# A change to a kernel

A Trainium2 kernel in raw Bass. Each change is traced through the code before it is run; then its result is given, and at the end why.

## The inputs

From the reference program:

~~~python
kernel_name = 'mk_hybrid_d1_jaxref_r4_5c9068'
~~~

The reference program's inputs, by name, type and shape:

~~~text
L0_attn_a_x: float32 [4, 1024, 256]
L0_attn_a_ln_gamma: float32 [256]
L0_attn_a_ln_beta: float32 [256]
L0_attn_a_w_qkv: float32 [256, 768]
L0_attn_a_b_qkv: float32 [768]
L0_attn_a_w_out: float32 [256, 256]
L0_attn_a_b_out: float32 [256]
L0_attn_b_Wk: float32 [64, 256]
L0_attn_b_Wv: float32 [64, 256]
L0_attn_b_Wq: float32 [64, 256]
L0_attn_b_Wo: float32 [256, 64]
L0_attn_b_ckw: float32 [64, 4]
L0_attn_b_ckb: float32 [64]
L0_attn_b_cvw: float32 [64, 4]
L0_attn_b_cvb: float32 [64]
L0_attn_b_cqw: float32 [64, 4]
L0_attn_b_cqb: float32 [64]
L0_attn_b_mW1: float32 [64, 64]
L0_attn_b_mW2: float32 [64, 64]
L0_attn_b_aW: float32 [64, 256]
L0_attn_b_ab: float32 [64]
L0_attn_b_eW: float32 [64, 256]
L0_attn_b_eb: float32 [64]
L0_attn_b_tW: float32 [64, 256]
L0_attn_b_tb: float32 [64]
L0_attn_b_norm_g: float32 [256]
L0_attn_b_gW: float32 [256, 256]
L0_attn_b_gb: float32 [256]
L0_ffn_weight: float32 [256, 256]
~~~

## The kernel

This version passes the check below. Parts that the changes do not touch are left out, as marked.

~~~python
from collections import namedtuple
from contextlib import ExitStack
import numpy as np
import concourse.bass as bass
from concourse import mybir
ALU = mybir.AluOpType
ACT = mybir.ActivationFunctionType
AX = mybir.AxisListType
F32 = mybir.dt.float32
F32R = mybir.dt.float32r
P = 128
B, T, C = 4, 1024, 256
TOK = B * T
H, HD = 16, 16
CH = C // P
CHUNK = 512
NCH = TOK // CHUNK
TPC = CHUNK // P
NT = TOK // P
# ... lines 20 to 23 left out
        self.eng, self.sem, self.base, self.k = eng, sem, 0, 0
# ... lines 25 to 34 left out
NCOLS = 20
# ... lines 36 to 39 left out
def moments(dve, steps, src, stats, mv, ready, passed):
# ... lines 41 to 45 left out
    for i in range(n):
        ins = dve.bn_aggr(mv[:, i, :], stats[:, i, :])
    ins.then_inc(ready, 1)
def normalise(dve, src, mv, rstd, dst, ready):
    n = src.shape[1]
    for i in range(n):
        ins = dve.tensor_scalar(dst[:, i, :], src[:, i, :], mv[:, i, 0:1], rstd[:, i:i + 1], ALU.subtract, ALU.mult)
    ins.then_inc(ready, 1)
# ... lines 54 to 60 left out
def inverse_deviation(pool, steps, var, const, tmp, rstd, ready):
    steps.did(pool.tensor_tensor(tmp, var, scalar(const, S_LN_EPS, tmp.shape), ALU.add))
    steps.settle()
    pool.tensor_tensor(rstd, tmp, scalar(const, S_MINUS_HALF, rstd.shape), ALU.pow).then_inc(ready, 1)
# ... lines 65 to 73 left out
HP = GH // 2
# ... lines 75 to 87 left out
def load_stacks(sp, qk_parts, stacks, g, slot):
    for qk, stack, part in ((0, stacks["q"], Q_PART), (1, stacks["k"], K_PART)):
        src = qk_parts[qk, bass.ds(g * CG, CG)].rearrange("(hp par d) a t -> par d a hp t", par=2, d=HD)
        for par, base in enumerate(BASES):
            for i in range(PAIRS):
                sp.dma_start(stack[slot][base + i * HD:base + (i + 1) * HD], src[par][:, part[i]]).then_inc(stacks["loaded"][slot], 16)
def project(nc, cols, rows, const, w, qk_parts, stacks, v_all, x_all, heads):
    with ExitStack() as ctx:
# ... lines 96 to 99 left out
        def sem(name):
            sems.append(nc.alloc_semaphore("p1_" + name))
            return sems[-1]
# ... lines 103 to 107 left out
        stats, mv = sb("stats", [P, NCH, TPC, 6]), sb("mv", [P, NCH, TPC, 2])
        ln_mul, ln_add = sb("ln_mul", [P, 2]), sb("ln_add", [P, 2])
        tmp, rstd = sb("var_eps", [P, NCH, 2, TPC]), sb("rstd", [P, NCH, 2, TPC])
        shift, gain = sb("shift", [P, NCH, TPC]), sb("gain", [P, NCH, TPC])
# ... lines 112 to 114 left out
        ps_t = ctx.enter_context(nc.psum_tensor("ps_t", [P, CH, CHUNK], F32))
# ... lines 116 to 124 left out
        own, passed, var_ready, rstd_ready, sums_ready = map(sem, ("vector_steps", "passed", "variance", "rstd", "gain_and_shift"))
# ... lines 126 to 128 left out
        x_c = w["x"].rearrange("(n i p) c -> n p i c", i=TPC, p=P)
# ... lines 130 to 132 left out
        def _(sp):
            for n in range(NCH):
                sp.dma_start(x_all[:, tiles(n)], x_c[n]).then_inc(x_in[n], 16)
# ... lines 136 to 161 left out
        def _(pool):
            made = Steps(pool, consts)
            steps = Steps(pool, pool_own)
            ident, i2 = const["ident"], const["ident2"]
            for tile, value in ((ident[:], 0.0), (ones[:], 1.0), (ln_mul[:, 0:1], 1.0), (ln_mul[:, 1:2], 1.0 + LN_EPS),
# ... lines 167 to 171 left out
            made.did(pool.affine_select(out=ident[:], in_=ident[:], compare_op=ALU.not_equal, fill=1.0, base=0,
                                        pattern=[[-1, P]], channel_multiplier=1))
            made.did(pool.memset(const["zeros"][:], 0.0))
            def deviation(n):
                pool.wait_ge(var_ready, n + 1)
                v = mv[:, n, :, 1].unsqueeze(1).to_broadcast([P, 2, TPC])
# ... lines 178 to 182 left out
                pool.tensor_tensor(rstd[:, n], tmp[:, n], scalar(const, S_MINUS_HALF, [P, 2, TPC]), ALU.pow).then_inc(rstd_ready, 1)
                pool.wait_ge(rstd_ready, n + 1)
                pool.tensor_tensor(gain[:, n], rstd[:, n, 0], scalar(const, S_ONE, [P, TPC]), ALU.add).then_inc(sums_ready, 1)
                steps.did(pool.tensor_tensor(tmp[:, n, 0], mv[:, n, :, 0], rstd[:, n, 0], ALU.mult))
                steps.settle()
                pool.tensor_tensor(shift[:, n], scalar(const, S_ZERO, [P, TPC]), tmp[:, n, 0], ALU.subtract).then_inc(sums_ready, 1)
# ... lines 189 to 200 left out
            for lo in (0, HALF):
                part = slice(lo, lo + HALF)
                made.did(pool.affine_select(out=i2[part], in_=i2[part], compare_op=ALU.not_equal, fill=1.0, base=0,
# ... lines 204 to 216 left out
        def _(dve):
            steps, ternary = Steps(dve, own), Steps(dve, ternary_steps)
            def norm(n):
                dve.wait_ge(x_in[n], 16)
                moments(dve, steps, x_all[:, tiles(n)], stats[:, n], mv[:, n], var_ready, passed)
            def put_h(n):
# ... lines 223 to 225 left out
                normalise(dve, x_all[:, tiles(n)], mv[:, n], rstd[:, n, 1], h[n % 2], h_ready)
            def lower_weights():
                dve.wait_ge(vec_in, 16)
                dve.wait_ge(consts, 11)
                for c in range(CH):
                    dve.tensor_scalar(beta[:, c], ones[:], cols[:, COL_BETA + c:COL_BETA + c + 1], None, ALU.mult).then_inc(beta_ready, 1)
                for c in range(CH):
                    dve.wait_ge(whi_ready, c + 1)
                    dve.scalar_tensor_tensor(out=r32(wq_lo[:, c]), in0=wq[:, c], scalar=cols[:, COL_GAMMA + c:COL_GAMMA + c + 1],
# ... lines 235 to 241 left out
            def column_bias():
                dve.wait_ge(col_bias, 1)
                dve.tensor_tensor(cols[:, COL_BQK:COL_BQK + 4], cols[:, COL_BQK:COL_BQK + 4], ps_v[:, 0, 1, 0:4], ALU.add).then_inc(col_biased, 1)
# ... lines 245 to 249 left out
            def left(n, j):
                dve.wait_ge(hi_ready, 4 * n + j + 1)
                dve.scalar_tensor_tensor(out=r32(parts[:, n % 2, j, 1]), in0=ps_qk[:, j], scalar=cols[:, COL_BQK + j:COL_BQK + j + 1],
# ... lines 253 to 301 left out
        def _(act):
            act.dma_start(cols[:], w["cols"]).then_inc(vec_in, 16)
# ... lines 304 to 312 left out
            def plus_y(n):
                act.wait_ge(sums_ready, 2 * n + 2)
                act.wait_ge(h_ready, n + 1)
                for i in range(TPC):
                    at = x_all[:, TPC * n + i]
                    ins = act.activation(at, at, ACT.Identity, bias=shift[:, n, i:i + 1], scale=gain[:, n, i:i + 1])
                ins.then_inc(x_taken, 1)
            def splits(n):
                for j in range(4):
# ... lines 322 to 324 left out
                    act.activation(r32(parts[:, n % 2, j, 0]), ps_qk[:, j], ACT.Identity,
                                   bias=cols[:, COL_BQK + j:COL_BQK + j + 1]).then_inc(hi_ready, 1)
# ... lines 327 to 330 left out
            for c in range(CH):
                act.activation(r32(wq_hi[:, c]), wq[:, c], ACT.Identity, scale=cols[:, COL_GAMMA + c:COL_GAMMA + c + 1]).then_inc(whi_ready, 1)
# ... lines 333 to 342 left out
        def _(pe):
            def transposes(n):
# ... lines 345 to 347 left out
                for c in range(CH):
                    for i in range(TPC):
                        ins = pe.transpose(ps_t[:, c, i * P:(i + 1) * P], h[n % 2][:, i, c * P:(c + 1) * P], const["ident"][:])
# ... lines 351 to 420 left out
def attend(nc, rows, const, x_all, qk_parts, stacks, v_all, oT, inverse, heads):
    with ExitStack() as ctx:
        def sb(name, shape, dt=F32):
            return ctx.enter_context(nc.sbuf_tensor(name, shape, dt))
        def sem(name):
            return ctx.enter_context(nc.semaphore("p2_" + name))
# ... lines 427 to 436 left out
        ps_o = ctx.enter_context(nc.psum_tensor("ps_o", [P, CHUNK], F32))
# ... lines 438 to 441 left out
        neg_rows = nc.dram_tensor("neg_rows", (QC, 32, P), F32).ap()
# ... lines 443 to 452 left out
        def _(sp):
            def place_max(g, slot, qc):
# ... lines 455 to 458 left out
                rows_of = neg_rows[qc].rearrange("(a hp par t) q -> par a hp (t q)", a=2, hp=HP, par=2)
                for par, base in enumerate(BASES):
                    sp.dma_start(q_st[slot][base + MROW:base + ROWS, :, qc * CHUNK:(qc + 1) * CHUNK], rows_of[par]).then_inc(m_in[qc], 16)
# ... lines 462 to 581 left out
        def _(pe):
# ... lines 583 to 615 left out
            def weigh_last(g, u, qc, kt, half, first):
                if kt:
                    weigh(g, u, qc, kt - 1, half)
                elif qc:
                    weigh(g, u, 0, KT - 1, half)
                elif not first:
# ... lines 622 to 654 left out
HALF = 64
LO, HI = slice(0, HALF), slice(HALF, P)
MC = 128
NM = T // MC
SMALL_C, SMALL_E, SMALL_AB, SMALL_F, SMALL_THETA, SMALL_K2 = range(6)
HALO = 3
Mix = namedtuple("Mix", ("on_sync on_gpsimd on_scalar on_vector on_tensor keys_stored scans_stored terms_stored last_terms memory_terms scan_steps mean_ready aqb_ready kq_ready pre sig_ea sig_t vT kce zT hT G aqb kv_c q_c zT_lo eta keep ab C_ z hid ps_p ps_t ps_a states_zeroed th_ready f_ready gates_ready gate_ready th_taken hT_ready gate_taken g_ready kv_taken"))
Remember = namedtuple("Remember", "on_sync on_gpsimd on_scalar on_vector on_tensor")
def mix(ctx, nc, const, cols, oT, inverse, heads, x_all, gate_all, mem, states):
    def sb(name, shape, dt=F32):
        return ctx.enter_context(nc.sbuf_tensor("p3_" + name, shape, dt))
    def sem(name):
        return ctx.enter_context(nc.semaphore("p3_" + name))
# ... lines 668 to 671 left out
    hT, zT, zT_lo = two("hT", [P, CH, CHUNK]), two("zT", [P, CH, CHUNK]), sb("zT_lo", [P, CH, CHUNK])
    z, hid = sb("z", [P, TPC, C]), sb("hid", [P, TPC, C])
    stats, mv = sb("stats", [P, 2, 2, TPC, 6]), sb("mv", [P, 2, 2, TPC, 2])
    rstd, tmp = sb("rstd", [P, 2, 2, TPC]), sb("tmp", [P, 2, 2, TPC])
# ... lines 676 to 687 left out
    ps_a = ctx.enter_context(nc.psum_tensor("p3_a", [P, 2, 2, C], F32))
    ps_t = ctx.enter_context(nc.psum_tensor("p3_t", [P, CH, CHUNK], F32))
    ps_p = ctx.enter_context(nc.psum_tensor("p3_p", [P, 4, CHUNK], F32))
# ... lines 691 to 702 left out
    states_zeroed, zTlo_ready, last_taken = sem("states_zeroed"), sem("zT_lo"), sem("last_columns")
# ... lines 704 to 742 left out
        for it in ITERATIONS:
# ... lines 744 to 797 left out
    def on_gpsimd(pool):
# ... lines 799 to 808 left out
        for before, _, _, part in convolutions:
            pool.memset(before[0][part, 0:HALO], 0.0).then_inc(zeros_set, 1)
        def deviation(n, k, var_ready, ready):
            pool.wait_ge(var_ready, n + 1)
            inverse_deviation(pool, steps, mv[:, n % 2, k, :, 1], const, tmp[:, n % 2, k], rstd[:, n % 2, k], ready)
# ... lines 814 to 817 left out
        for it in ITERATIONS:
# ... lines 819 to 830 left out
    def on_scalar(act, first_sigmoids, first_a_squares, first_e_squares):
        def project_copies(n):
            s = n % 2
            theta_b = cols[HI, COL_THETA_B:COL_THETA_B + 1]
# ... lines 835 to 847 left out
            act.activation(sig_ea[:], ps_p[:, 2], ACT.Sigmoid, bias=cols[:, COL_GATE_B:COL_GATE_B + 1]).then_inc(p_taken, 1)
            act.wait_ge(sig_ready, 2 * n + 1)
            act.activation(sig_t[HI], sig_t[HI], ACT.Sigmoid).then_inc(sig_ready, 1)
        def oldest_taps(n):
            s = n % 2
            act.wait_ge(p_taken, 3 * n + 2)
            if s:
                for before, _, _, part in convolutions:
                    act.activation(before[1][part, 0:HALO], before[0][part, CHUNK:], ACT.Copy).then_inc(halo_set, 1)
# ... lines 857 to 861 left out
            for before, after, col, part in convolutions:
                act.activation(after[s][part], before[s][part, 0:CHUNK], ACT.Identity, bias=cols[part, col + 4:col + 5],
                               scale=cols[part, col:col + 1]).then_inc(pre_ready, 1)
# ... lines 865 to 911 left out
        for it in ITERATIONS:
# ... lines 913 to 953 left out
    def on_vector(dve, first_a, first_errors, first_gradients):
        steps_z, steps_h, steps_c, steps_s = Steps(dve, own_z), Steps(dve, own_h), Steps(dve, own_c), Steps(dve, own_s)
        def add_out(n):
# ... lines 957 to 960 left out
            moments(dve, steps_z, x_of(n), stats[:, n % 2, 0], mv[:, n % 2, 0], var_z, passed)
        def put_z(n):
# ... lines 963 to 965 left out
            normalise(dve, x_of(n), mv[:, n % 2, 0], rstd[:, n % 2, 0], z, z_ready)
        def add_ffn(n):
            dve.wait_ge(z_ready, n + 1)
            for k in range(2):
                dve.wait_ge(f_ready, 2 * n + k + 1)
                dve.tensor_tensor(x_of(n, 2 * k, 2 * k + 2), x_of(n, 2 * k, 2 * k + 2), ps_a[:, k], ALU.add).then_inc(x2_ready, 1)
            dve.wait_ge(x2_ready, 2 * n + 2)
            moments(dve, steps_h, x_of(n), stats[:, n % 2, 1], mv[:, n % 2, 1], var_h, passed)
        def put_h(n):
# ... lines 975 to 977 left out
            normalise(dve, x_of(n), mv[:, n % 2, 1], rstd[:, n % 2, 1], hid, h_ready)
        def tap(n, j):
# ... lines 980 to 984 left out
            for before, after, col, part in convolutions:
                ins = dve.scalar_tensor_tensor(out=after[s][part], in0=before[s][part, j:j + CHUNK], scalar=cols[part, col + j:col + j + 1],
                                               in1=after[s][part], op0=ALU.mult, op1=ALU.add)
# ... lines 988 to 999 left out
        def lower_zT(n):
# ... lines 1001 to 1003 left out
            dve.scalar_tensor_tensor(out=r32(zT_lo[:]), in0=ps_t[:], scalar=const["ternary_scale"][:], in1=zT[n % 2][:],
                                     op0=ALU.mult, op1=ALU.subtract).then_inc(zTlo_ready, 1)
        dve.wait_ge(zeros_set, ZEROS)
        for it in ITERATIONS:
# ... lines 1008 to 1019 left out
            if valid(it + 2):
                add_ffn(it + 2)
# ... lines 1022 to 1039 left out
    def on_tensor(pe, first_keys, first_errors, first_backward):
        ident = const["ident"]
# ... lines 1042 to 1046 left out
        def turn(src, done):
            for c in range(CH):
                for i in range(TPC):
                    ins = pe.transpose(ps_t[:, c, i * P:(i + 1) * P], src[:, i, c * P:(c + 1) * P], ident[:])
            ins.then_inc(done, 1)
        def out_products(n):
            pe.wait_ge(heads["divided"], n + 1)
            for k in range(2):
                if valid(n - 3):
                    pe.wait_ge(gate_taken, 2 * (n - 3) + k + 1)
                elif valid(n - 2):
                    pe.wait_ge(x2_ready, 2 * (n - 2) + k + 1)
                elif n:
                    pe.wait_ge(x1_ready, 2 * (n - 1) + k + 1)
                token_products(k, o[n % 2], w_out, w_ready)
        def ternary_products(k, n):
            for i in range(2 * k, 2 * k + 2):
                for j, rows_j in enumerate((zT[n % 2], zT_lo)):
# ... lines 1065 to 1068 left out
        def ffn_products(n):
            pe.wait_ge(zTlo_ready, n + 1)
# ... lines 1071 to 1082 left out
        def turn_z(n):
# ... lines 1084 to 1086 left out
            elif n:
                pe.wait_ge(zTlo_ready, n)
            turn(z, zT_turned)
        def turn_h(n):
            pe.wait_ge(h_ready, n + 1)
            if valid(n + 1):
                pe.wait_ge(zTlo_ready, n + 2)
# ... lines 1094 to 1108 left out
        def gate_means(n):
            pe.wait_ge(p_taken, 3 * n + 3)
            for j, part in enumerate((LO, HI)):
                pe.matmul(ps_p[:, j], const["mean"][part], sig_ea[part], start=True, stop=True).then_inc(mean_ready, 1)
        def key_products(n):
# ... lines 1114 to 1117 left out
            for i in range(TPC):
                ins = pe.transpose(ps_p[:, 3, i * P:(i + 1) * P], kv_c[s][:, i * P:(i + 1) * P], ident[:])
# ... lines 1120 to 1133 left out
        for it in ITERATIONS:
# ... lines 1135 to 1157 left out
                turn_h(it + 2)
            if valid(it + 4):
                out_products(it + 4)
    return Mix(on_sync, on_gpsimd, on_scalar, on_vector, on_tensor, keys_stored, scans_stored, terms_stored, last_terms, memory_terms, own_s, mean_ready, aqb_ready, kq_ready, pre, sig_ea, sig_t, vT, kce, zT, hT, G, aqb, kv_c, q_c, zT_lo, eta, keep, ab, C_, z, hid, ps_p, ps_t, ps_a, states_zeroed, th_ready, f_ready, gates_ready, gate_ready, th_taken, hT_ready, gate_taken, g_ready, kv_taken)
def remember(ctx, nc, const, rows, w, mem, x_all, gate_all, out, heads, start, m):
    def sb(name, shape, dt=F32):
        return ctx.enter_context(nc.sbuf_tensor("p4_" + name, shape, dt))
    def sem(name):
        return ctx.enter_context(nc.semaphore("p4_" + name))
    def two(name, shape):
        return [sb(f"{name}{s}", shape) for s in range(2)]
    def flat(tile, rows, width, at=0):
        shape = tile.shape
        ap = tile[:]
        if len(shape) == 3:
            ap = ap.rearrange("p a b -> p (a b)")
        ap = ap[:, at:at + rows * width]
        return ap.rearrange("p (a b) -> p a b", a=rows)
    def halves(tile, rows, width):
        return [flat(tile, rows, width, at) for at in (0, rows * width)]
    def blocks(ap, j):
        return ap.rearrange("p b (j n) -> p b j n", j=j)
    w_o, w_t = const["w_o"], const["ternary"]
    kF, aF, ws1, ws2 = start["kF"], start["aF"], [start["ws1"], flat(m.pre[0][0], B, P)], [start["ws2"], flat(m.pre[1][0], B, P)]
    eF, w2, rF = start["eF"], start["w2"], start["rF"]
    vF = [flat(m.sig_ea, B, MC), flat(m.sig_t, B, MC)]
    vT, kce, small = [m.vT[0], flat(m.pre[1][1], B, HALF)], [m.kce[0], flat(m.pre[0][1], B, P)], two("small", [P, B, 6])
    aqb, G, C_, ab = (halves(tile, B, MC) for tile in (m.zT[0], m.zT[1], m.hT[0], m.hT[1]))
    g1, g2 = ([blocks(ap, 2) for ap in halves(tile, B, P)] for tile in heads["o"])
    ace, mixer = (blocks(ap, 2) for ap in halves(heads["inverse"][0], B, P))
    sgF = flat(heads["inverse"][1], B, MC)
    sgT, aT = flat(heads["inverse"][1], B, HALF, B * MC), flat(heads["inverse"][1], B, HALF, B * MC + B * HALF)
    (ds, u), (eT, dz) = halves(m.G[0], B, HALF), halves(m.aqb[0], B, HALF)
    sq, sq_act = flat(m.kv_c[0], B, HALF), m.q_c[0].rearrange("p (j b n) -> p j b n", j=2, b=B)
    sg2, h, hab, G2 = (flat(tile, B, MC) for tile in (m.eta[0], m.keep[0], m.ab[0], m.C_[0]))
    z, junk = m.z, m.hid
    zT, zT_lo = sb("zT", [P, CH, B * P]), m.zT_lo
    norms, factor = sb("norms", [P, 6, B]), sb("factor", [P, B])
    ms, ms_last = sb("ms", [P, 3, B]), sb("ms_last", [P, 3, B])
    moments_of = [(sb("stats" + k, [P, B, 6]), sb("mv" + k, [P, B, 2]), sb("rstd" + k, [P, B]), sb("tmp" + k, [P, B])) for k in ("", "_last")]
    stats, mv, rstd, tmp = moments_of[0]
    shift = sb("shift", [P, B])
    bank = [m.ps_p[:, 0], m.ps_p[:, 1], m.ps_t[:, 0], m.ps_t[:, 1]]
    ps_o, ps_g = m.ps_a, m.ps_p[:, 2:4]
    NEAR = slice(0, B * HALF)
    def cols(b, n):
        return slice(b * n, (b + 1) * n)
    def split(ap):
        return ap.rearrange("p (b n) -> p b n", b=B)
    w_in, set0 = start["weights_loaded"], m.states_zeroed
    keys_in, chain_in, out_in = ([sem(f"{k}{s}") for s in range(2)] for k in ("keys_values", "chain_terms", "output_terms"))
    z_ready, sg_ready, aF_ready, aT_ready = map(sem, ("z1_in_psum", "sigmoids_and_w2", "aF", "aT"))
    p_ready, e_ready, da_ready, slope_ready, lhs_ready = map(sem, ("predictions_in_psum", "eF_and_eT", "da_in_psum", "slope", "mixer_and_ace"))
    squares_a, squares_e, norm_ready, pow_ready, g_ready, st_ready, ws_ready = map(sem, (
        "a_norms", "e_norms", "gradient_norms", "inverse_norms", "gradients", "states_in_psum", "states"))
    z2_ready, sg2_ready, h_ready, ah_ready, G2_ready, hab_ready, r_ready, rF_ready = map(sem, (
        "z2_in_psum", "sigmoid_2", "h", "ah_in_psum", "G2", "h_scaled", "r_in_psum", "rF"))
# ... lines 1215 to 1221 stand in the diff
    out_c = out.rearrange("(b c p) n -> c p b n", b=B, p=P)
    x_c, gate_c = ([a[:].rearrange("p (b c) n -> p c b n", b=B)[:, c] for c in range(NM)] for a in (x_all, gate_all))
    def valid(c):
        return 0 <= c < NM
    LAST = NM - 1
    HB = B // 2
    STEPS = range(NM)
    def part(tile, k):
        return tile if k is None else tile[:, HB * k:HB * (k + 1)]
    def batches(k):
        return range(B) if k is None else range(HB * k, HB * (k + 1))
    def upto(c, k):
        return c + 1 + (k or 0)
    def hidden_ps(k):
        return split(bank[3][:]) if k is None else bank[3 - k][:, 0:HB * MC].rearrange("p (b n) -> p b n", b=HB)
    def out_ps(c):
        return m.ps_p[:, 0:2].rearrange("p k (a n) -> p k a n", a=2) if c == LAST - 1 else ps_o
    def ffn_ps(c):
        return m.ps_p[:, 0:2] if c == LAST - 1 else ps_g
    def ms_of(c):
        return ms_last if c == LAST else ms
    last_zT, last_zT_lo = (halves(tile, CH, HB * P) for tile in (m.zT[0], m.zT[1]))
# ... lines 1244 to 1250 stand in the diff
            return m.rearrange("p (b c) n -> c p b n", b=B)[c]
        return m.rearrange("p (b c n) -> c p b n", b=B, c=NM)[c]
    def on_sync(sp):
        def load_keys(c):
            s = c % 2
            if c > 1:
                sp.wait_ge(ws_ready, 2 * (c - 1))
            kv = terms("kv", c)
            for dst, src in ((kF[s][LO], kv[LO]), (vF[s][HI], kv[HI])):
                sp.dma_start(dst, src).then_inc(keys_in[s], 16)
        def load_chain(c):
            s = c % 2
            if c == 1:
                sp.wait_ge(m.scan_steps, 2 * (NCH - 1) + 1)
            for dst, src in ((vT[s][:], terms("vT", c)), (kce[s][:], terms("kce", c)), (small[s][:], terms("small", c))):
                sp.dma_start(dst, src).then_inc(chain_in[s], 16)
        def load_out(c):
            s = c % 2
            if c > 1:
                sp.wait_ge(r_ready, c - 1)
            for dst, name in ((aqb, "aqb"), (G, "G"), (C_, "C"), (ab, "ab")):
                sp.dma_start(dst[s][:], terms(name, c)).then_inc(out_in[s], 16)
        def store(c):
            sp.wait_ge(x4_ready, 2 * c + 2)
            sp.dma_start(out_c[c], x_c[c]).then_inc(x4_out, 16)
        def first_keys():
            m.keys_stored(sp, 0)
            sp.wait_ge(m.mean_ready, 2 * NCH)
            load_keys(0)
        m.on_sync(sp, first_keys)
        m.terms_stored(sp, 0)
        load_chain(0)
        sp.wait_ge(m.th_ready, NCH)
        load_keys(1)
        load_chain(1)
        m.scans_stored(sp, 0)
        sp.wait_ge(m.f_ready, 2 * NCH)
        sp.wait_ge(m.gates_ready, 2 * NCH)
        load_out(0)
        load_out(1)
        for c in STEPS:
            if c == NM // 2 - 1:
                m.keys_stored(sp, 1)
                m.terms_stored(sp, 1)
                m.scans_stored(sp, 1)
            if c and valid(c + 1):
                load_keys(c + 1)
                load_chain(c + 1)
                load_out(c + 1)
            if c == 0:
                m.last_terms(sp)
            if valid(c - 3):
                store(c - 3)
        store(LAST - 2)
        store(LAST - 1)
        for k in range(2):
            sp.wait_ge(x4_ready, 2 * LAST + k + 1)
            sp.dma_start(part(out_c[LAST], k), part(x_c[LAST], k)).then_inc(x4_out, 16)
        sp.wait_ge(x4_out, 16 * (NM + 1))
    def on_tensor(pe):
        ident = const["ident"]
# ... lines 1312 to 1315 left out
        def c1(c):
# ... lines 1317 to 1320 left out
                pe.wait_ge(da_taken, c)
            each(lambda b: pe.matmul(bank[0][LO, cols(b, MC)], ws1[s][:, b, 0:HALF], kF[s][:, b], start=True, stop=True), z_ready)
            each(lambda b: pe.matmul(bank[1][:, cols(b, HALF)], kF[s][:, b], ws1[s][:, b, 0:HALF], start=True, stop=True), z_ready)
            if c:
                pe.wait_ge(ws_ready, 2 * c)
            each(lambda b: pe.transpose(bank[2][:, cols(b, HALF)], ws2[s][LO, b], ident[LO, 0:HALF]), z_ready)
        def c2(c):
            s = c % 2
            pe.wait_ge(aF_ready, c + 1)
            each(lambda b: pe.matmul(bank[0][HI, cols(b, MC)], ws2[s][:, b, 0:HALF], aF[s][:, b], start=True, stop=True), p_ready)
            pe.wait_ge(sg_ready, 3 * c + 3)
            each(lambda b: pe.matmul(bank[2][:, cols(b, HALF)], aF[s][:, b], ws2[s][:, b, 0:HALF], start=True, stop=True), p_ready)
        def c3(c):
            pe.wait_ge(aT_ready, c + 1)
            pe.wait_ge(e_ready, 2 * c + 1)
            each(lambda b: pe.matmul(bank[1][:, cols(b, HALF)], eF[:, b], w2[:, b], start=True, stop=True), da_ready)
        def c4(c):
            s = c % 2
            pe.wait_ge(lhs_ready, c + 1)
            pe.wait_ge(chain_in[s], 16 * 3 * (c // 2 + 1))
            for j, (lhs, grad, state) in enumerate(((kce[s], g1[s], ws1[s]), (ace, g2[s], ws2[s]))):
                pe.wait_ge(g_ready, 2 * c + j + 1)
                for b in range(B):
                    o_b = bank[2 * j][:, cols(b, P)]
                    lhs_b = lhs[:, b] if j == 0 else lhs[:, b].rearrange("p a n -> p (a n)")
                    pe.matmul(o_b, lhs_b, grad[:, b].rearrange("p a n -> p (a n)"), start=True, stop=False)
                    ins = pe.matmul(o_b, mixer[:, b].rearrange("p a n -> p (a n)"), state[:, b], start=False, stop=True)
                ins.then_inc(st_ready, 1)
        def o1(c, k=None):
            s = c % 2
            pe.wait_ge(out_in[s], 16 * 4 * (c // 2 + 1))
            pe.wait_ge(rF_ready, c)
            pe.wait_ge(g_ready, 2 * c + 2)
            for i, b in enumerate(batches(k)):
                pe.matmul(hidden_ps(k)[:, i], g1[s][:, b].rearrange("p a n -> p (a n)"), G[s][:, b], start=True, stop=False)
                ins = pe.matmul(hidden_ps(k)[:, i], ws1[s][:, b], aqb[s][:, b], start=False, stop=True)
            ins.then_inc(z2_ready, 1)
        def o2(c, k=None):
            pe.wait_ge(h_ready, upto(c, k))
            for i, b in enumerate(batches(k)):
                ins = pe.matmul(hidden_ps(k)[:, i], aF[c % 2][:, b], h[:, b], start=True, stop=True)
            ins.then_inc(ah_ready, 1)
        def o3(c, k=None):
            s = c % 2
            pe.wait_ge(G2_ready, upto(c, k))
            pe.wait_ge(hab_ready, upto(c, k))
            for i, b in enumerate(batches(k)):
                pe.matmul(hidden_ps(k)[LO, i], g2[s][:, b, 0], G2[:, b], start=True, stop=False)
                ins = pe.matmul(hidden_ps(k)[LO, i], ws2[s][:, b, 0:HALF], hab[:, b], start=False, stop=True)
            ins.then_inc(r_ready, 1)
        def o4(c, k=None):
            pe.wait_ge(rF_ready, upto(c, k))
            if c == LAST:
                pe.wait_ge(gated, LAST - 1)
            elif c < LAST - 1:
                pe.wait_ge(gated, c)
            for b in batches(k):
# ... lines 1378 to 1398 stand in the diff
                        ins = pe.matmul(ffn_ps(c)[:, b // 2, cols(b % 2, C)], r32(rows_j[:, g, cols(i, P)]), r32(w_t[:, g]),
                                        start=j == 0 and g == 0, stop=j == 1 and g == CH - 1)
                if b % 2:
                    ins.then_inc(f_ready, 1)
        def first_keys():
            pe.wait_ge(w_in, WEIGHTS)
            pe.wait_ge(set0, 10)
            pe.wait_ge(m.gate_ready, 2 * NCH)
            pe.wait_ge(m.th_taken, NCH - 1)
            pe.wait_ge(m.hT_ready, NCH)
            c1(0)
        m.on_tensor(pe, first_keys, lambda: c2(0), lambda: c3(0))
        for c in STEPS:
            if c == 1:
                pe.wait_ge(m.th_taken, NCH)
                pe.wait_ge(m.gate_taken, 2 * NCH)
            if valid(c - 1):
                o1(c - 1)
            if c:
                c2(c)
            if valid(c - 1):
                o2(c - 1)
            if c:
                c3(c)
            if valid(c - 3):
                turn(c - 3)
            if valid(c - 1):
                o3(c - 1)
            if valid(c - 3):
                ffn(c - 3)
            if valid(c + 1):
                c4(c)
                c1(c + 1)
                if valid(c - 1):
                    o4(c - 1)
        o1(LAST, 0)
        o1(LAST, 1)
        o4(LAST - 1)
        o2(LAST, 0)
        o2(LAST, 1)
        o3(LAST, 0)
        o3(LAST, 1)
        o4(LAST, 0)
        o4(LAST, 1)
        turn(LAST - 2)
        ffn(LAST - 2)
        turn(LAST - 1)
        turn(LAST, 0)
        turn(LAST, 1)
        ffn(LAST - 1)
        ffn(LAST, 0)
        ffn(LAST, 1)
    def on_scalar(act):
        def c1(c):
            act.wait_ge(z_ready, 3 * c + 1)
            act.activation(sgF[LO], split(bank[0][LO]), ACT.Sigmoid).then_inc(sg_ready, 1)
            act.wait_ge(z_ready, 3 * c + 2)
            act.activation(sgT[:], split(bank[1][:, NEAR]), ACT.Sigmoid).then_inc(sg_ready, 1)
            act.wait_ge(z_ready, 3 * c + 3)
            act.activation(w2[HI], split(bank[2][HI, NEAR]), ACT.Copy).then_inc(sg_ready, 1)
# ... lines 1459 to 1462 left out
        def c4(c):
            for j, state in enumerate((ws1, ws2)):
                act.wait_ge(st_ready, 2 * c + j + 1)
                act.activation(state[1 - c % 2][:], split(bank[2 * j][:]), ACT.Copy).then_inc(ws_ready, 1)
        def sigmoid2(c, k=None):
            act.wait_ge(z2_ready, upto(c, k))
            act.activation(part(sg2, k), hidden_ps(k), ACT.Sigmoid).then_inc(sg2_ready, 1)
        def r_out(c, k=None):
            act.wait_ge(r_ready, upto(c, k))
            act.activation(part(rF[LO], k), hidden_ps(k)[LO], ACT.Copy).then_inc(rF_ready, 1)
        def mean_squares(c, k=None):
            act.wait_ge(o_ready, upto(c, k))
            if c:
                act.wait_ge(ms_ready, B * c + HB * (k or 0))
# ... lines 1477 to 1479 left out
        def put_z(c):
            act.wait_ge(shift_ready, 2 * (c - LAST + 2) + 2)
            act.wait_ge(zT_turned, c)
            for b in range(B):
                ins = act.activation(z[:, b], x_c[c][:, b], ACT.Identity, bias=shift[:, b:b + 1], scale=rstd[:, b:b + 1])
            ins.then_inc(zn_ready, 1)
        def copy_zT(c, k=None):
            act.wait_ge(zT_turned, upto(c, k))
            if c == LAST - 1:
                act.wait_ge(f_ready, 2 * c)
            act.activation(r32(turned(zT, last_zT, k)), turned_ps(c, k), ACT.Identity, scale=const["ternary_scale"][:]).then_inc(zT_ready, 1)
# ... lines 1491 to 1525 left out
    def on_gpsimd(pool):
# ... lines 1527 to 1553 left out
        def scale_h(c, k=None):
            pool.wait_ge(h_ready, upto(c, k))
            if c:
                pool.wait_ge(r_ready, c)
            pool.tensor_tensor(part(hab, k), part(h, k), part(ab[c % 2], k), ALU.mult).then_inc(hab_ready, 1)
        def bias_gate(c):
# ... lines 1560 to 1562 left out
            pool.tensor_tensor(gate_c[c], gate_c[c], rows[:, ROW_GB:ROW_GB + 1].to_broadcast([P, B, C]), ALU.add).then_inc(gate_ready, 1)
# ... lines 1564 to 1574 left out
        def deviation(c, k=None):
            _, mv, rstd, tmp = moments_of[c == LAST]
            pool.wait_ge(var_ready, upto(c, k))
            if c == LAST - 1:
                pool.wait_ge(zn_ready, c)
            variance_steps.at(upto(c, k) - 1)
            inverse_deviation(pool, variance_steps, part(mv[:, :, 1], k), const, part(tmp[:], k), part(rstd[:], k), rstd_ready)
        def negative_means(c):
            pool.wait_ge(rstd_ready, c + 1)
            pool.tensor_tensor(tmp[:], mv[:, :, 0], rstd[:], ALU.mult).then_inc(shift_ready, 1)
            pool.wait_ge(shift_ready, 2 * (c - LAST + 2) + 1)
            pool.tensor_tensor(shift[:], scalar(const, S_ZERO, [P, B]), tmp[:], ALU.subtract).then_inc(shift_ready, 1)
# ... lines 1587 to 1611 left out
    def on_vector(dve):
        norm_steps, stat_steps = Steps(dve, own_n), Steps(dve, own_s)
        def c1(c):
            dve.wait_ge(sg_ready, 3 * c + 1)
            dve.tensor_tensor(aF[c % 2][LO], split(bank[0][LO]), sgF[LO], ALU.mult).then_inc(aF_ready, 1)
# ... lines 1617 to 1620 left out
            dve.tensor_tensor(aT[:], split(bank[1][:, NEAR]), sgT[:], ALU.mult).then_inc(aT_ready, 1)
        def c2(c):
            dve.wait_ge(p_ready, 2 * c + 1)
            dve.tensor_tensor(eF[HI], split(bank[0][HI]), vF[c % 2][HI], ALU.subtract).then_inc(e_ready, 1)
            dve.wait_ge(p_ready, 2 * c + 2)
            if c:
                dve.wait_ge(squares_e, B * c)
            else:
                m.terms_stored(dve, 0)
            dve.wait_ge(chain_in[c % 2], 16 * 3 * (c // 2 + 1))
            dve.tensor_tensor(eT[:], split(bank[2][:, NEAR]), vT[c % 2][:], ALU.subtract).then_inc(e_ready, 1)
        def lower_zT(c, k=None):
            dve.wait_ge(zT_ready, upto(c, k))
            dve.scalar_tensor_tensor(out=r32(turned(zT_lo, last_zT_lo, k)), in0=turned_ps(c, k), scalar=const["ternary_scale"][:], in1=turned(zT, last_zT, k),
                                     op0=ALU.mult, op1=ALU.subtract).then_inc(zTlo_ready, 1)
        def c3(c):
            s = c % 2
            norm_steps.at(NORM_STEPS * c)
            dve.wait_ge(squares_a, B * (c + 1))
            dve.wait_ge(squares_e, B * (c + 1))
            norm_steps.did(dve.scalar_tensor_tensor(out=norms[:, 2], in0=norms[:, 0], scalar=0.04, in1=norms[:, 1], op0=ALU.mult, op1=ALU.mult))
            dve.wait_ge(da_ready, c + 1)
            dve.wait_ge(slope_ready, c + 1)
            dve.tensor_tensor(dz[:], split(bank[1][:, NEAR]), ds[:], ALU.mult).then_inc(da_taken, 1)
            dve.wait_ge(da_taken, c + 1)
            norm_steps.settle()
            for b in range(B):
                norm_steps.did(dve.tensor_tensor_reduce(sq[:, b], dz[:, b], dz[:, b], small[s][:, b, SMALL_K2:SMALL_K2 + 1], norms[:, 2, b:b + 1],
                                                        ALU.mult, ALU.add, norms[:, 3, b:b + 1]))
            norm_steps.settle()
            dve.tensor_scalar(norms[:, 4], norms[:, 3], RMS_EPS ** 2, None, ALU.max).then_inc(norm_ready, 1)
            if valid(c - 3):
                lower_zT(c - 3)
            dve.wait_ge(pow_ready, c + 1)
            norm_steps.did(dve.scalar_tensor_tensor(out=factor[:], in0=norms[:, 5], scalar=1.0, in1=small[s][:, :, SMALL_THETA], op0=ALU.min, op1=ALU.mult))
            norm_steps.settle()
            for src, dst in ((dz, g1), (eT, g2)):
                dve.tensor_tensor(dst[s][:], src[:].unsqueeze(2).to_broadcast([P, B, 2, HALF]),
                                  factor[:].unsqueeze(2).unsqueeze(3).to_broadcast([P, B, 2, HALF]), ALU.mult).then_inc(g_ready, 1)
        def o1(c, k=None):
            dve.wait_ge(sg2_ready, upto(c, k))
            if c:
                dve.wait_ge(hab_ready, c)
            dve.tensor_tensor(part(h, k), hidden_ps(k), part(sg2, k), ALU.mult).then_inc(h_ready, 1)
        def o2(c, k=None):
            dve.wait_ge(ah_ready, upto(c, k))
            dve.tensor_tensor(part(G2, k), hidden_ps(k), part(C_[c % 2], k), ALU.mult).then_inc(G2_ready, 1)
        def scale_output(c, k=None):
            dve.wait_ge(rms_ready, c + 1)
            dve.wait_ge(gate_ready, c + 1)
            for b in batches(k):
                ins = dve.scalar_tensor_tensor(out=gate_c[c][:, b], in0=out_ps(c)[:, b // 2, b % 2], scalar=ms_of(c)[:, 2, b:b + 1], in1=gate_c[c][:, b],
                                               op0=ALU.mult, op1=ALU.mult)
            ins.then_inc(gated, 1)
        def add_output(c, k=None):
            dve.wait_ge(gated, upto(c, k))
            dve.tensor_tensor(part(x_c[c], k), part(x_c[c], k), part(gate_c[c], k), ALU.add).then_inc(y_ready, 1)
        def statistics(c, k=None):
            stats, mv, _, _ = moments_of[c == LAST]
            stat_steps.at(B * c + HB * (k or 0))
            dve.wait_ge(y_ready, upto(c, k))
            if 0 < c < LAST:
                dve.wait_ge(zn_ready, c)
            moments(dve, stat_steps, part(x_c[c], k), part(stats, k), part(mv, k), var_ready, passed)
# ... lines 1685 to 1693 stand in the diff
                x_k = x_c[c][:, 2 * i:2 * i + 2]
                dve.tensor_tensor(x_k, x_k, ffn_ps(c)[:, i].rearrange("p (a n) -> p a n", a=2), ALU.add).then_inc(x4_ready, 1)
        m.on_vector(dve, lambda: c1(0), lambda: c2(0), lambda: c3(0))
        for c in STEPS:
            if c:
                c1(c)
            if valid(c - 3):
                put_z(c - 3)
            if valid(c - 1):
                o1(c - 1)
            if c:
                c2(c)
            if valid(c - 1):
                o2(c - 1)
            if c:
                c3(c)
            if valid(c - 3):
                add_ffn(c - 3)
            if valid(c - 2):
                scale_output(c - 2)
                if valid(c + 1):
                    add_output(c - 2)
                    statistics(c - 2)
        o1(LAST, 0)
        o1(LAST, 1)
        o2(LAST, 0)
        o2(LAST, 1)
        add_output(LAST - 2)
        statistics(LAST - 2)
        scale_output(LAST - 1)
        add_output(LAST - 1)
        scale_output(LAST, 0)
        scale_output(LAST, 1)
        statistics(LAST - 1)
        add_output(LAST, 0)
        add_output(LAST, 1)
# ... lines 1730 to 1738 stand in the diff
        add_ffn(LAST - 1)
        add_ffn(LAST, 0)
        add_ffn(LAST, 1)
    return Remember(on_sync, on_gpsimd, on_scalar, on_vector, on_tensor)
def mix_and_remember(nc, const, cols, rows, w, oT, inverse, heads, x_all, gate_all, mem, out):
    with ExitStack() as ctx:
        def sb(name, shape):
            return ctx.enter_context(nc.sbuf_tensor("p4_" + name, shape, F32))
        start = {k: [sb(f"{k}{i}", [P, B, MC]) for i in range(2)] for k in ("kF", "aF")}
        start.update(ws1=sb("ws1", [P, B, P]), ws2=sb("ws2", [P, B, P]), eF=sb("eF", [P, B, MC]), w2=sb("w2", [P, B, HALF]), rF=sb("rF", [P, B, MC]))
        start["weights_loaded"] = ctx.enter_context(nc.semaphore("p4_weights_loaded"))
        states = (start["ws1"][HI], start["ws2"][HI], start["kF"][0][HI], start["kF"][1][HI], start["aF"][0][HI], start["aF"][1][HI],
                  start["eF"][LO], start["w2"][LO], start["rF"][HI], const["w_o"][HI])
        first = mix(ctx, nc, const, cols, oT, inverse, heads, x_all, gate_all, mem, states)
        then = remember(ctx, nc, const, rows, w, mem, x_all, gate_all, out, heads, start, first)
        block = ctx.enter_context(nc.Block())
        @block.sync
        def _(sp):
            for tile, name in ((start["ws1"], "m1T"), (start["ws2"], "m2T")):
                sp.dma_start(tile[LO].rearrange("p b (j n) -> p (b j) n", j=2),
                             w[name].unsqueeze(1).to_broadcast([HALF, 2 * B, HALF])).then_inc(start["weights_loaded"], 16)
            then.on_sync(sp)
        @block.gpsimd
        def _(pool):
            first.on_gpsimd(pool)
            then.on_gpsimd(pool)
        @block.scalar
        def _(act):
            then.on_scalar(act)
        @block.vector
        def _(dve):
            then.on_vector(dve)
        @block.tensor
        def _(pe):
            then.on_tensor(pe)
_INS = ["x", "w_qkv", "cols", "row_vectors", "w_ffn", "w_out", "w_p", "w_gate", "w_o", "m1T", "m2T"]
def build(nc, t, out):
    with ExitStack() as ctx:
        def sb(name, shape, dt=F32):
            return ctx.enter_context(nc.sbuf_tensor(name, shape, dt))
        def dram(name, shape, dt=F32):
            return nc.dram_tensor(name, shape, dt).ap()
        cols, rows, x_all = sb("cols", [P, NCOLS]), sb("rows", [P, 4, C]), sb("x_all", [P, NT, C])
        const = {"ident": sb("ident", [P, P]), "minus_ident": sb("minus_ident", [P, P]), "ident2": sb("ident2", [P, HALF]),
                 "zeros": sb("zeros", [P, MC]), "mean": sb("mean", [P, P]), "scalars": sb("scalars", [P, len(SCALARS)]),
                 "ab_init": sb("ab_init", [P, 1]), "signed_mean": sb("signed_mean", [P, 1]), "ternary": sb("ternary", [P, CH, C]), "ternary_scale": sb("ternary_scale", [P, 1]),
                 "w_out": sb("w_out", [P, CH, C]), "w_p": sb("w_p", [P, CH, 3 * P]), "w_gate": sb("w_gate", [P, CH, C]), "w_o": sb("w_o", [P, C])}
        qk_parts = dram("qk_parts", (2, B * C, PARTS, T))
        oT, inverse = dram("oT", (NG * P, T)), dram("inverse_sums", (B * H, T))
        heads = {"o": [sb(f"heads{i}", [P, CH, CHUNK]) for i in range(2)], "inverse": [sb(f"inverse{i}", [P, CH, CHUNK]) for i in range(2)],
                 "loaded": [ctx.enter_context(nc.semaphore(f"heads{i}_loaded")) for i in range(2)],
                 "divided": ctx.enter_context(nc.semaphore("heads_divided"))}
        with ExitStack() as attention:
            v_all = attention.enter_context(nc.sbuf_tensor("v_all", [P, NG, KT, CG], F32))
            stacks = {k: [attention.enter_context(nc.sbuf_tensor(f"{k}_stack{i}", [P, HP, T], F32)) for i in range(SLOTS)] for k in "qk"}
            stacks["loaded"] = [attention.enter_context(nc.semaphore(f"stack{i}_loaded")) for i in range(SLOTS)]
            project(nc, cols, rows, const, t, qk_parts, stacks, v_all, x_all, heads)
# ... lines 1796 to 1799 left out
        mix_and_remember(nc, const, cols, rows, t, oT, inverse, heads, x_all, gate_all, mem, out.rearrange("b t c -> (b t) c"))
_OUTS = [((B, T, C), "float32")]
def lay_out(inp):
# ... lines 1803 to 1807 left out
    cols = np.zeros((P, NCOLS), np.float32)
    for v, at in ((attn("ln_gamma"), COL_GAMMA), (attn("ln_beta"), COL_BETA), (attn("b_qkv")[:2 * C], COL_BQK)):
        cols[:, at:at + v.size // P] = v.reshape(-1, P).T
    for part, at, n in ((LO, COL_KV, "ck"), (HI, COL_KV, "cv"), (LO, COL_Q, "cq")):
        cols[part, at:at + 4] = memo(n + "w")
        cols[part, at + 4] = memo(n + "b")
    for part, at, n in ((LO, COL_GATE_B, "eb"), (HI, COL_GATE_B, "ab"), (HI, COL_THETA_B, "tb")):
        cols[part, at] = memo(n)
    a["cols"] = cols
# ... lines 1817 to 1833 left out
~~~

## The check

Each version is built for the chip and then run in the instruction-level simulator with its race detector on. The run must end, and the outputs must be finite and agree with the reference within bounds. A version can fail by a data race, a semaphore race, a deadlock, NaN or inf, wrong values, a read of memory that it has not written, or a refusal by the build. The simulator fills memory that was never written with NaN and refuses most reads of bytes that still belong to an earlier tile.

## Change 1, to the kernel above

~~~diff
--- before.py
+++ after.py
@@ -1215,7 +1215,7 @@
     o_ready, ms_ready, rms_ready, gated, y_ready = map(sem, ("out_in_psum", "mean_squares", "inverse_rms", "gated", "y"))
     var_ready, rstd_ready, zn_ready, zT_turned, zT_ready, f_ready, x4_ready, x4_out = map(sem, (
         "variance", "rstd", "z", "zT_in_psum", "zT", "ffn_in_psum", "x4", "x4_stored"))
-    zTlo_ready, shift_ready = sem("zT_lo"), sem("shift")
+    zTlo_ready, shift_ready, last_zn = sem("zT_lo"), sem("shift"), sem("last_z")
     da_taken, passed, gate_ready = sem("da_taken"), sem("passed"), sem("gate_biased")
     NORM_STEPS, WEIGHTS = B + 2, 16 * 2
     own_n, own_s, own_p, own_v, own_a = map(sem, ("norm_steps", "stats_steps", "mean_square_steps", "variance_steps", "slope_steps"))
@@ -1244,7 +1244,9 @@
     def turned(tile, last, k):
         return tile[:] if k is None else last[k]
     def turned_ps(c, k):
-        return ffn_ps(c) if k is None else ps_g[:, k].rearrange("p (g n) -> p g n", g=CH)
+        return ffn_ps(c) if k is None else bank[2 + k][:, 0:CH * HB * P].rearrange("p (g n) -> p g n", g=CH)
+    def rows_of(c):
+        return gate_c[0] if c == LAST else z
     def terms(name, c):
         m = mem[name]
         if len(m.shape) == 3:
@@ -1378,21 +1380,23 @@
                 ins = pe.matmul(out_ps(c)[:, b // 2, b % 2], rF[:, b], w_o[:], start=True, stop=True)
             ins.then_inc(o_ready, 1)
         def turn(c, k=None):
-            pe.wait_ge(zn_ready, upto(c, k))
+            pe.wait_ge(zn_ready, c + 1) if c < LAST else pe.wait_ge(last_zn, k + 1)
             if c == 0:
                 pe.wait_ge(m.g_ready, NCH)
                 pe.wait_ge(m.kv_taken, NCH)
             if c == LAST - 1:
                 pe.wait_ge(gated, c + 1)
-            else:
-                pe.wait_ge(x4_ready, 2 * (c if c < LAST else LAST - 1))
+            elif c < LAST:
+                pe.wait_ge(x4_ready, 2 * c)
             for g in range(CH):
                 for i, b in enumerate(batches(k)):
-                    ins = pe.transpose(turned_ps(c, k)[:, g, cols(i, P)], z[:, b, g * P:(g + 1) * P], ident[:])
+                    ins = pe.transpose(turned_ps(c, k)[:, g, cols(i, P)], rows_of(c)[:, b, g * P:(g + 1) * P], ident[:])
             ins.then_inc(zT_turned, 1)
         def ffn(c, k=None):
             pe.wait_ge(zT_ready, upto(c, k))
             pe.wait_ge(zTlo_ready, upto(c, k))
+            if c == LAST:
+                pe.wait_ge(x4_ready, 2 * (LAST - 1))
             for i, b in enumerate(batches(k)):
                 for j, rows_j in enumerate((turned(zT, last_zT, k), turned(zT_lo, last_zT_lo, k))):
                     for g in range(CH):
@@ -1685,9 +1689,9 @@
         def put_z(c, k=None):
             _, mv, rstd, _ = moments_of[c == LAST]
             dve.wait_ge(rstd_ready, upto(c, k))
-            if c:
+            if 0 < c < LAST:
                 dve.wait_ge(zT_turned, c)
-            normalise(dve, part(x_c[c], k), part(mv, k), part(rstd, k), part(z, k), zn_ready)
+            normalise(dve, part(x_c[c], k), part(mv, k), part(rstd, k), part(rows_of(c), k), last_zn if c == LAST else zn_ready)
         def add_ffn(c, k=None):
             for i in range(2) if k is None else (k,):
                 dve.wait_ge(f_ready, 2 * c + i + 1)
@@ -1730,9 +1734,9 @@
         lower_zT(LAST - 2)
         statistics(LAST, 0)
         statistics(LAST, 1)
-        add_ffn(LAST - 2)
         put_z(LAST, 0)
         put_z(LAST, 1)
+        add_ffn(LAST - 2)
         lower_zT(LAST - 1)
         lower_zT(LAST, 0)
         lower_zT(LAST, 1)
~~~

### Trace

1. Hunks in order.
   - Hunk 1 adds semaphore `last_zn`.
   - Hunk 2 moves `turned_ps(LAST, k)` from `ps_g[:, k]` to `bank[2 + k]`, and adds `rows_of`, which gives `gate_c[0]` for LAST and `z` otherwise.
   - Hunk 3 changes the waits of PE `turn`, makes it read `rows_of(c)`, and puts an `x4_ready` wait into `ffn(LAST)`.
   - Hunk 4 drops the `zT_turned` wait of DVE `put_z(LAST)`, whose destination becomes `gate_c[0]` and whose semaphore becomes `last_zn`.
   - Hunk 5 moves DVE `add_ffn(LAST - 2)` behind the two `put_z(LAST, k)`.

2. Constants and shapes. T = 1024 and MC = 128, so NM = 8, LAST = 7, B = 4, HB = 2, CH = 2. `bank[2]` and `bank[3]` are `ps_t[:, 0]` and `ps_t[:, 1]`, 512 fp32 each. `CH * HB * P` = 512, one full bank; the rearrangement gives [P, 2, 256], and `cols(i, P)` with i = 0, 1 stays within 256. `gate_c[0]` is [P, 4, 256] with its last dim contiguous; `part` slices the batch dim, and `batches(k)` in `turn` uses absolute b, so both name the same rows. The operands are legal: SBUF into PE and PSUM out.

3. Do the transposes overwrite live data in `bank[2]` or `bank[3]`? `hidden_ps(0)` is bank 3 and `hidden_ps(1)` is bank 2, so `turn(LAST, 0)` overwrites the hidden bank of half 1. The last reader of each half is ACT `r_out`, incrementing `rF_ready`. That semaphore counts 7 for chunks 0 to 6, then 8 and 9. PE runs `o4(LAST, 0)` with `rF_ready` >= 8 and `o4(LAST, 1)` with >= 9, both before any `turn(LAST, k)`. The DVE readers `o1` and `o2` precede through `h_ready` and `G2_ready`, which PE waits on in `o2` and `o3`. The c4 state copies from bank 2 end with chunk 6, and `c1(LAST)` waits `ws_ready` >= 14. The banks are free.

4. Does anything else use those banks during the tail? `out_ps(LAST)` is `ps_o`; `out_ps(6)` and `ffn_ps(6)` are `ps_p[:, 0:2]`; `ffn_ps(5)` and `ffn_ps(7)` are `ps_p[:, 2:4]`. None touches `ps_t`. ACT `copy_zT(7, k)` reads `bank[2 + k]` after `zT_turned` >= 8 or 9, and DVE `lower_zT(7, k)` reads it after `zT_ready` >= 8 or 9. So ACT and DVE never meet in one half's bank. While ACT copies bank 2, PE may write bank 3, which the Trainium skill's PSUM page allows, since its collision rule is per bank and quadrant.

5. Is `ps_g` still guarded? Formerly `turn(LAST)` waited `x4_ready` >= 12 before writing there. Now its first writer after `ffn(5)` is `ffn(LAST, 0)`, which has `pe.wait_ge(x4_ready, 2 * (LAST - 1))`, again 12. `add_ffn` increments twice per chunk, so chunks 0 to 5 give exactly 12, and `add_ffn(5)` has read both banks. `ffn(LAST, 0)` writes bank index b // 2 = 0 and half 1 writes index 1; both lie behind the wait.

6. Does `turn(6)` keep its guard? Its branch still waits `gated` >= 7, which frees `ps_p[:, 0:2]` after `scale_output(6)`. Chunks below 6 keep `x4_ready` >= 2c.

7. Who last touched `gate_c[0]` before `put_z(7)`? Pool `bias_gate` writes it, and `scale_output(0)` waits `gate_ready` >= 1. DVE `scale_output(0)` then rewrites it and `add_output(0)` reads it in the trip c = 2, followed by `statistics(0)` waiting `y_ready` >= 1. So DVE has seen the read finish, long before the tail. `store` takes only `x_c`. No printed reader of `gate_c[0]` remains.

8. Was the dropped `zT_turned` >= 7 wait needed? It protected `z` from being rewritten while `turn(6)` read it. The destination is no longer `z`, so that hazard is gone. Sources: `x_c[7]`, with `mv` and `rstd` from `moments_of[True]`; `rstd_ready` >= 8 and 9 still orders Pool's results. Later DVE work has its own waits: `lower_zT(6)` needs `zT_ready` >= 7, itself behind `zT_turned` >= 7.

9. Semaphore counts. `last_zn` gets one increment per half from DVE only, on the last tensor_scalar of `normalise`; PE waits for 1 then 2. VectorE is a strict FIFO per the Trainium skill's TensorE page, and each wait admits one increment. `zn_ready` now ends at 7: DVE 0 to 4 and ACT 5 and 6. Its printed waits are `turn` c + 1 up to 7, `statistics` up to 6 and `deviation(6)` 6. None needs 8. A wait in left-out lines of Pool or ACT cannot be checked.

10. Does the new order on DVE close a cycle? DVE: `lower_zT(5)`, statistics of 7, `put_z(7, 0)`, `put_z(7, 1)`, `add_ffn(5)`, `lower_zT(6)`.
    - `put_z(7)` needs Pool `deviation(7, k)`. Pool's `deviation(6)` needs `zn_ready` >= 6 from ACT `put_z(5)`, which needs `shift_ready` 2 and `zT_turned` >= 5.
    - ACT `put_z(6)` needs `zT_turned` >= 6 from `turn(5)`, which needs `x4_ready` >= 10, reached by `add_ffn(4)` in trip 7.
    - None of these needs `add_ffn(5)`.
    - `add_ffn(5)` needs `f_ready` from PE `ffn(5)`, whose `zTlo_ready` comes from the earlier `lower_zT(5)`.
    - `ffn(7)` needs `x4_ready` 12, which DVE gives before `lower_zT(6)`, hence before `ffn(6)` can pass.
    The call order on Pool and ACT is left out, but no printed wait there depends on `x4_ready`.

11. Can the earlier transpose let ACT overwrite live SBUF? `copy_zT(7, k)` writes halves of `m.zT[0]`, where `aqb` was, and `lower_zT` writes `m.zT[1]`, where `G` was. Their last readers are PE `o1(7, k)`, whose completion precedes `zT_turned` 8 since matmuls complete in program order. `zT` and `zT_lo` for chunk 6 are separate tensors; `copy_zT(6)` still waits `f_ready` >= 12.

12. Are the values the same? `z` and `gate_c[0]` hold the same normalised rows for chunk 7. `add_ffn(5)` changes only `x_c[5]`, which `put_z(7)` does not read; the residual of chunk 7 is added later. One further semaphore is far from the printed counts filling the 256 on the core, of which some are reserved, though that total cannot be formed.

13. Weighing. The riskiest new access is `turn(LAST, 0)` into `bank[2]`, closed by `o4(LAST, 1)` waiting `rF_ready` >= 9; next is `ffn(LAST)` into `ps_g`, closed by its new `x4_ready` wait. No fault was found in the printed lines; what remains is an unseen wait on `zn_ready` beyond 7. The forecast is that the version passes.

Verdict before the run: it passes the check (chance of passing: 89 in 100).

### Result

The version passed the check.

## Why change 1 passed

A near version failed with a semaphore race:

~~~text
SemaphoreRace: DVE (I-14088) increments semaphore 219:p4_z from 7 to 8 and is not ordered after PE (I-15657)'s wait for it >= 7, which can be met by Activation (I-13022) (incremented it to 7) and also by this update: on hardware the wait may pass after either.
~~~

From that version to this one:

~~~diff
--- before.py
+++ after.py
@@ -1216,5 +1216,5 @@
     var_ready, rstd_ready, zn_ready, zT_turned, zT_ready, f_ready, x4_ready, x4_out = map(sem, (
         "variance", "rstd", "z", "zT_in_psum", "zT", "ffn_in_psum", "x4", "x4_stored"))
-    zTlo_ready, shift_ready = sem("zT_lo"), sem("shift")
+    zTlo_ready, shift_ready, last_zn = sem("zT_lo"), sem("shift"), sem("last_z")
     da_taken, passed, gate_ready = sem("da_taken"), sem("passed"), sem("gate_biased")
     NORM_STEPS, WEIGHTS = B + 2, 16 * 2
@@ -1245,5 +1245,5 @@
         return tile[:] if k is None else last[k]
     def turned_ps(c, k):
-        return ffn_ps(c) if k is None else bank[k][:, 0:CH * HB * P].rearrange("p (g n) -> p g n", g=CH)
+        return ffn_ps(c) if k is None else bank[2 + k][:, 0:CH * HB * P].rearrange("p (g n) -> p g n", g=CH)
     def rows_of(c):
         return gate_c[0] if c == LAST else z
@@ -1381,5 +1381,5 @@
             ins.then_inc(o_ready, 1)
         def turn(c, k=None):
-            pe.wait_ge(zn_ready, upto(c, k))
+            pe.wait_ge(zn_ready, c + 1) if c < LAST else pe.wait_ge(last_zn, k + 1)
             if c == 0:
                 pe.wait_ge(m.g_ready, NCH)
@@ -1692,5 +1692,5 @@
             if 0 < c < LAST:
                 dve.wait_ge(zT_turned, c)
-            normalise(dve, part(x_c[c], k), part(mv, k), part(rstd, k), part(rows_of(c), k), zn_ready)
+            normalise(dve, part(x_c[c], k), part(mv, k), part(rstd, k), part(rows_of(c), k), last_zn if c == LAST else zn_ready)
         def add_ffn(c, k=None):
             for i in range(2) if k is None else (k,):
~~~

The place most likely to break was the counting of `zn_ready`. ACT `put_z` raises `zn_ready` for chunks 5 and 6, DVE `put_z` for chunks 0 to 4 and, before, for chunk 7. The change removes from DVE `put_z(LAST)` the wait `zT_turned` >= 7, through `if 0 < c < LAST:`. That wait had protected `z`, and it had also ordered DVE's increment to 8 after PE's `turn(6)`, whose own wait was `zn_ready` >= 7.

The near version drops the same wait but still passes `zn_ready`. Its message names exactly that: DVE takes p4_z from 7 to 8, not ordered after PE's wait for >= 7, which ACT's increment or DVE's could meet. On such a schedule `turn(6)` could read `z` before ACT has written it.

In this version `last_zn if c == LAST else zn_ready` and `pe.wait_ge(last_zn, k + 1)` keep DVE's two increments for chunk 7 on their own semaphore. `zn_ready` ends at 7. The rule, from the message, is that a wait must not be meetable, in place of the increment it counts on, by another increment that is not ordered after the wait.

The bank move from `bank[k]` to `bank[2 + k]` also separates the two versions; the message does not concern it, and its effect alone is not run.

On a chip. No chip run of this version is shown, and a pass in the simulator leaves that open.

The trace in hindsight. The forecast was right. Step 9 decided it: `last_zn` has one producer, and `zn_ready` ends at 7. Step 8 asked only whether the dropped wait protected `z`; it did not say that the wait also ordered the increments, which step 9's split makes needless.

Step 9's list of printed `zn_ready` waits is complete. The last clause of step 10 holds only for waits that name `x4_ready`: by the step's own account ACT `put_z(6)` reaches `x4_ready` >= 10 through `turn(5)`, which `add_ffn(4)` meets. In step 12 "far from" had no count behind it; the message numbers p4_z 219. 

Steps 9 and 10 left open Pool and ACT lines not printed; the pass shows that no `zn_ready` wait beyond 7 hangs and that the new DVE order closes no cycle in the simulator.

To carry over. When a change removes a wait before an incrementing instruction, check whether that wait also kept this engine's increment behind another engine's wait on the shared semaphore; if so, a separate semaphore for that increment removes the race.
